# A change to a kernel

A Trainium2 kernel in raw Bass. Each change is traced through the code before it is run; then its result is given, and at the end why.

## The inputs

The reference program's inputs, by name, type and shape:

~~~text
x: float32 [8, 112, 512]
ctx_2048: float32 [8, 375, 512]
L0_attn_W_Q: float32 [16, 128, 512]
L0_attn_W_K: float32 [16, 128, 512]
L0_attn_W_V: float32 [16, 128, 512]
L0_attn_W_O: float32 [16, 512, 128]
L0_xattn_Wq: float32 [512, 512]
L0_xattn_Wg: float32 [512, 512]
L0_xattn_bg: float32 [512]
L0_xattn_Wkv: float32 [1024, 512]
L0_xattn_Wo: float32 [512, 512]
L0_ffn_router_weight: float32 [8, 512]
L0_ffn_router_bias: float32 [8]
L0_ffn_gate_up_proj: float32 [8, 512, 1024]
L0_ffn_gate_up_proj_bias: float32 [8, 1024]
L0_ffn_down_proj: float32 [8, 512, 512]
L0_ffn_down_proj_bias: float32 [8, 512]
~~~

## The kernel

This version passes the check below. Parts that the changes do not touch are left out, as marked.

~~~python
from contextlib import ExitStack
import concourse.bass as bass
from concourse import mybir
ALU = mybir.AluOpType
ACT = mybir.ActivationFunctionType
AX = mybir.AxisListType
F32 = mybir.dt.float32
F32R = mybir.dt.float32r
U32 = mybir.dt.uint32
P = 128
LN_EPS, DEN_EPS = 1e-5, 1e-6
ALPHA, LIMIT = 1.702, 7.0
CAP = 288
# ... lines 14 to 18 left out
def decoder_layer(nc: bass.Bass, t: dict, out: bass.AP):
    NB, S, D = t["x"].shape
    T = NB * S
    KC = D // P
    NP_ = t["w_qkv"].shape[0]
    E = P
    HALF = T // 2
    NT = T // P
# ... lines 27 to 29 left out
    NE = t["w_gu"].shape[0]
# ... lines 31 to 38 left out
    with ExitStack() as ctx:
# ... lines 40 to 48 left out
        before = sb("before", [P, P])
# ... lines 50 to 93 left out
        banks = [ctx.enter_context(nc.psum_tensor(f"bank{i}", [P, 512], F32)) for i in range(8)]
# ... lines 95 to 117 left out
        def bits(ap):
            return ap.bitcast(F32)
# ... lines 120 to 169 left out
        row = f("row", 32112, NT, L)
        x2T = f("x2T", 37104, 2, KC, P)
        raw_dnb = f("raw_dnb", 38128, D)
        dn_b = [one("dnb_hi", 42352, D), one("dnb_lo", 38128, D)]
        scoreT = [one(f"scoreT{i}", 19968 + i * T, T) for i in range(2)]
        GU_AT, DN_AT = (10752, 38768), (26112, 19968)
        w_gu = [r(f"w_gu{s}", a, (KC, 2 * D)) for s, a in enumerate(GU_AT)]
        raw_gu = [raw_of(f"raw_gu{s}", a, (KC, 2 * D)) for s, a in enumerate(GU_AT)]
        w_dn = [r(f"w_dn{s}", a, (KC, D)) for s, a in enumerate(DN_AT)]
        raw_dn = [raw_of(f"raw_dn{s}", a, (KC, D)) for s, a in enumerate(DN_AT)]
        xg = [f(f"xg{s}", 46960 + 1536 * s, 3, D) for s in range(3)]
        meta = f("meta", 35760, 3, NE, NE + 1)
        x_g = [r(f"x_g{s}", a, (KC, CAP)) for s, a in enumerate((3584, 36208))]
        hT = [r(f"hT{s}", 5888 + 2304 * s, (KC, CAP)) for s in range(2)]
        y = f("y", 24064, 4, D)
        cols = f("cols", 18944, P)
        id_f = f("id_f", 19072, 3)
        id_n = f("id_n", 19080, 3, NT)
        sel = one("sel", 38768, 3 * T).rearrange("p (k t) -> p k t", k=3)
        y7 = one("y7", 41456, 6 * D).rearrange("p (a k d) -> p a k d", a=2, k=3)
        unused = f("unused", 44528, 2, D)
        gl = f("gl", 32112, 2, CAP)
        sg = f("sg", 32688, 2, CAP)
        up = f("up", 33264, 2, CAP)
        pr = f("pr", 33840, 2, CAP)
        hh = f("hh", 34416, 2, CAP)
        in_const = sem("in_const")
        in_late = sem("in_late")
        in_x = [sem(f"in_xt{k}") for k in range(KC)]
        in_acc = sem("in_acc")
        in_w0 = [sem(f"in_w0{i}") for i in range(KC + 2)]
        in_w = [sem(f"in_w{j}") for j in range(3)]
        in_wo = sem("in_wo")
        in_kv = [sem(f"in_kv{j}") for j in range(2)]
        in_c = [sem(f"in_c{j}") for j in range(2)]
        in_wq, in_wg, in_wxo = sem("in_wq"), sem("in_wg"), sem("in_wxo")
        in_dnb = sem("in_dnb")
        in_gu = [sem(f"in_gu{s}") for s in range(2)]
        in_dn = [sem(f"in_dn{s}") for s in range(2)]
        in_xg = [sem(f"in_xg{j}") for j in range(3)]
        in_last = [sem(f"in_last{s}") for s in range(2)]
        in_more = sem("in_more")
        in_meta = sem("in_meta")
        in_fin = [sem(f"in_fin{n}") for n in range(NT)]
        blank_out = sem("blank_out")
        base_out = sem("base_out")
        row_out = sem("row_out")
        add_done = sem("add_done")
        out_done = sem("out_done")
        names = """made x_hi x_lo w0_hi w0_lo w_hi w_lo wo_hi wo_lo q_mm v_mm qk_out v_out s_mm masked
            neg_max_ok exp_ok inv_ok prob_ok pt_mm pt_out z_mm z_hi z_lo o_mm o_add kv_hi kv_lo c_hi c_lo phi_ok
            ones_col sum_mm sum_out mv_ok ve_ok rs_ok ln_ok t_hi q2_phi wx_hi wx_lo
# ... lines 222 to 228 stand in the diff
        def wo_needs(n):
            return min(NB, -(-(n + 1) * P // S))
        def late_order():
            for n in range(CT):
                yield "ck", n, (1, 0)[(2 * n) % 2]
                yield "cv", n, (1, 0)[(2 * n + 1) % 2]
            for n in range(NT):
                yield "o", n, (1, 0)[n % 2]
            rest = [("ck", 3), ("cv", 3), ("t0", 0), ("t0", 1), ("ck", 4), ("t0", 2), ("t0", 3), ("cv", 4), ("t0", 4),
                    ("ck", 5), ("t0", 5), ("t0", 6), ("cv", 5)]
            rest += [("q", j) for j in range(2 * KC)] + [("g", j) for j in range(2 * KC)]
            for b, chunks in enumerate(CHUNKS):
                rest += [("num", 2 * b), ("num", 2 * b + 1)]
                for i, n in enumerate(chunks):
                    rest += [("ck", n)] + [("turn", b)] * (i == 0) + [("cv", n)]
                    rest += [("wo", b - 1)] * (i == 0 and b > 0)
            for b in range(4, 7):
                rest += [("num", 2 * b), ("num", 2 * b + 1), ("ck", b + 17), ("turn", b), ("cv", b + 17)]
                rest += [("wo", b - 1)]
            rest += [("num", 14), ("num", 15), ("turn", 7), ("wo", 6)]
            for i, (what, n) in enumerate(rest):
                yield what, n, (2, 3, 0, 1)[i % 4]
        def route_order():
            steps = []
            for n in range(5):
                steps += [("t1", n), ("rt", n)] + ([("rk", n)] if n < 4 else [])
            for i, (what, n) in enumerate(steps):
                yield what, n, 6 + i % 2
            last = [("rk", 4), ("st", 0), ("t1", 5), ("rt", 5), ("t1", 6), ("rk", 5), ("rt", 6), ("db", 0), ("rk", 6),
                    ("cnt", 0), ("db", 1), ("db", 2), ("st", 1), ("db", 3), ("db", 4), ("db", 5), ("db", 6)]
            for i, (what, n) in enumerate(last):
                yield what, n, (6, 4, 5, 7)[i % 4]
        place, times = {}, [0] * 8
        for what, n, k in [*late_order(), *route_order()]:
            times[k] += 1
            place[what, n] = (k, times[k])
        LAST = list(times)
        def bank(what, n):
            return banks[place[what, n][0]]
        def ready(what, n):
            k, turn = place[what, n]
            return full[k], turn
        def done(what, n):
            k, turn = place[what, n]
            return free[k], turn
        block = ctx.enter_context(nc.Block())
        WX = {"wq": 1, "wxo": 2, "wg": 3}
        HALVES = ((0, 4), (4, NT))
        PASSES = ((0, 0), (0, 1), (1, 0))
        def products(mm_out, lhs, rhs, n):
            for k in range(n):
                for i, (a, b) in enumerate(PASSES):
                    last = nc.tensor.matmul(mm_out, lhs(a, k), rhs(b, k), start=(k == 0 and i == 0),
                                            stop=(k == n - 1 and i == 2))
            return last
        FIRST = ((0, 1, 0, 1), (1, 2, 0, 1), *((0, 2, k, k + 1) for k in range(1, KC)), (2, 3, 0, KC))
        SPLITS = {0: ((3,), (), (), (), ()), 1: ((), (), (), (0,), (1, 2, 3))}
        def splits_at(e, q):
            if e + 1 == NE:
                return ()
            return SPLITS[e][q] if e in SPLITS else (q,) if q < KC else ()
        def gather_bank(e, k):
            return 4 + (3 * e + k) % 2 if e or k < 2 else 0
        def y_bank(e, k):
            return 6 + k if k < 2 else 4 + (e + 1) % 2
# ... lines 294 to 300 stand in the diff
            return NT + 3 + FIN.index(n)
        def x_rows_of(row0, rows):
            return x_rows[bass.ds(row0, rows), :]
        @block.sync
        def _(sp):
            for k in range(KC):
                sp.dma_start(raw_x[:, k, :], t["x_t"][:, k, :]).then_inc(in_x[k], 16)
                for i, (j0, j1, k0, k1) in enumerate(FIRST):
                    if i < 2 and k == 0 or i == k + 1 and k:
                        sp.dma_start(raw_w[:, j0:j1, k], t["w_qkv"][0, :, j0:j1, k]).then_inc(in_w0[i], 16)
            sp.dma_start(raw_w[:, 2], t["w_qkv"][0, :, 2]).then_inc(in_w0[KC + 1], 16)
            for dst, src in ((ident[:, :], "ident"), (causal[:, :], "causal"), (blocks[:, 0:P], "blocks"),
                             (iota[:, :], "iota"), (gate_b[:, :], "gate_b"), (rt_b[:, :], "rt_b"),
                             (rt_w[:, :, :], "rt_w"), (gu_b[:, :, :], "gu_b")):
                sp.dma_start(dst, t[src]).then_inc(in_const, 16)
            sp.dma_start(raw_o, t["w_o"][0]).then_inc(in_wo, 16)
            sp.dma_start(acc, t["x"].rearrange("b s d -> (b s) d").rearrange("(n p) d -> p n d", p=P)).then_inc(in_acc, 16)
            for dst, src in ((before[:, :], "before"), (all_ones[:, :], "all_ones")):
                sp.dma_start(dst, t[src]).then_inc(in_late, 16)
            def blank_out_of(i):
                rows = x_rows.rearrange("(g n v p) l -> g v p n l", p=P, v=3, n=NE)
                sp.dma_start(rows[i // 3, i % 3], blank[:, i % 3, :].unsqueeze(1).to_broadcast([P, NE, L]))\
                    .then_inc(blank_out, 16)
            def last_batch(p):
                sp.wait_ge(m["v_out"], 4 * (p + 1))
                for n in range(NT):
                    sp.dma_start(V[PART * n:PART * (n + 1), p % 2, NT, :], V[S:P, p % 2, n, :])\
                        .then_inc(in_last[p % 2], 16)
            def weights_in(p):
                for j in range(3):
                    if p == 1:
                        sp.wait_ge(m["w0_lo"], len(FIRST))
                    else:
                        sp.wait_ge(m["w_lo"], 3 * (p - 2) + j + 1)
                    sp.dma_start(raw_w[:, j], t["w_qkv"][p, :, j]).then_inc(in_w[j], 16)
            weights_in(1)
            for p in range(1, NP_):
                if p == 1:
                    sp.wait_ge(m["made"], 3)
                    sp.dma_start(y_acc[T:T + DUMP, :].rearrange("(v p) d -> p v d", p=P), blank[:, :, 0:D])\
                        .then_inc(base_out, 16)
                for i in range(2 * p - 2, min(2 * p, BLANKS)):
                    blank_out_of(i)
                if p in (3, 4):
                    sp.dma_start(raw_c[p - 3], t["ctx_t"][p - 3]).then_inc(in_c[p - 3], 16)
                if p + 1 < NP_:
                    weights_in(p + 1)
                last_batch(p - 1)
                sp.wait_ge(m["wo_lo"], p)
                sp.dma_start(raw_o, t["w_o"][p]).then_inc(in_wo, 16)
            sp.wait_ge(m["w_lo"], 3 * (NP_ - 1))
            sp.wait_ge(m["v_mm"], 4 * (NP_ - 1))
# ... lines 353 to 391 left out
            for e in range(NE):
                if e + 3 < NE:
                    sp.wait_ge(m["xg_mm"], 3 * (e + 1))
                    rows_in(xg[e % 3], (e + 3) * ROWS, in_xg[e % 3])
                if e + 2 < NE:
                    sp.wait_ge(m["gu_mm"], KC * (e + 1))
# ... lines 398 to 427 left out
            for n in FIN:
                if n + 1 < NT:
                    sp.wait_ge(m["fin_ok"], FIN_DONE.index(n) + 1)
# ... lines 431 to 435 left out
        def _(pool):
# ... lines 437 to 445 left out
                    .then_inc(m["rs_ok"], 1)
            def scatter(n):
                pool.wait_ge(m["slot_ok"], n + 2)
                pool.wait_ge(m["score_ok"], n + 1)
                if n == 0:
                    pool.wait_ge(blank_out, 16 * BLANKS)
                for j in range(2):
                    nc.gpsimd.indirect_dma_start(x_rows, bass.IndirectOffsetOnAxis(ap=slot_u[:, n, j:j + 1], axis=0),
                                                 row[:, n, :], None, bounds_check=NE * ROWS - 1, oob_is_err=True)\
                        .then_inc(row_out, 16)
            inverse_std(0, 0, 4, 1)
            inverse_std(0, 4, NT, 2)
            inverse_std(1, 0, 1, 3)
            for n in range(1, 5):
                inverse_std(1, n, n + 1, n + 3)
                scatter(n - 1)
            inverse_std(1, 5, 6, 8)
            scatter(4)
            inverse_std(1, 6, 7, 9)
            scatter(5)
            scatter(6)
            def gated(c, q):
                n = KC * c + q
                pool.wait_ge(m["sg_ok"], n + 1)
                if not (isinstance(c, int) and n < 2):
                    pool.wait_ge(m["hh_ok"], n - 1)
                nc.gpsimd.tensor_tensor(pr[:, q % 2], gl[:, q % 2], sg[:, q % 2], ALU.mult)\
                    .then_inc(m["pr_ok"], 1)
            def step():
                nc.gpsimd.tensor_tensor(tick[:, :], half[:, 0:1], half[:, 1:2], ALU.mult)
                pool.drain()
            def add_rows(c, number, slot):
                later = not isinstance(c, int)
                if later or c:
                    pool.wait_ge(add_done, 48 * (c - 1 if later else c))
                    if later:
                        step()
                for k, (p0, rows) in enumerate(PIECES):
                    pool.wait_ge(m["y_out"], 3 * c + k + 1)
                    if later:
                        step()
                    nc.gpsimd.indirect_dma_start(
                        y_acc, bass.IndirectOffsetOnAxis(ap=number(k, rows).bitcast(U32), axis=0),
                        y[0:rows, slot(k), :], None, bounds_check=T + DUMP - 1, oob_is_err=True, compute_op=ALU.add)\
                        .then_inc(add_done, 16)
            for e in range(NE + 1):
                if e < NE:
                    for q in range(KC):
                        gated(e, q)
                if e == 1:
                    pool.wait_ge(base_out, 16 * (NT + 1))
# ... lines 497 to 502 stand in the diff
                with pool.Fori(0, rounds) as j:
                    with pool.Fori(0, NE) as e:
                        c = NE + j * NE + e
                        for q in range(KC):
                            gated(c, q)
                        add_rows(c, lambda k, rows: more_id[0:rows, k:k + 1], lambda k: k)
                        pool.drain()
                pool.wait_ge(add_done, 48 * LAST_E + rounds * (48 * NE))
                step()
                for n in range(NT):
                    pool.wait_ge(in_fin[n], 16)
                pool.dma_start(acc, y_acc[0:T, :].rearrange("(n p) d -> p n d", p=P)).then_inc(add_done, 16)
                pool.wait_ge(add_done, 48 * LAST_E + rounds * (48 * NE) + 16)
                step()
            nc.gpsimd.tensor_tensor(tick[:, :], half[:, 0:1], half[:, 1:2], ALU.mult).then_inc(m["made"], 1)
            for n in FIN:
                inverse_std(2, n, n + 1, turn_of(n))
        @block.tensor
        def _(pe):
            late, route = late_order(), route_order()
            def take(of, what, n):
                assert next(of)[:2] == (what, n), (what, n)
                k, turn = place[what, n]
                if turn > 1:
                    pe.wait_ge(free[k], turn - 1)
                elif k in (4, 5):
                    pe.wait_ge(m["sum_out"], 2 * NB)
                return banks[k]
            def scores(p):
                pe.wait_ge(m["qk_out"], 8 * (p + 1))
                for g in range(4):
                    h, hf, n = g // 2, g % 2, 4 * p + g
                    if n >= 2:
                        pe.wait_ge(m["masked"], n - 1)
                    for j in range(BH):
                        mm = nc.tensor.matmul(banks[2 + g % 2][0:S, j * S:(j + 1) * S],
                                              qT[:, h, (hf * BH + j) * S:(hf * BH + j + 1) * S],
                                              batch_of(kT[:, h], hf * BH + j), start=True, stop=True)
                    mm.then_inc(m["s_mm"], 1)
            def out_tile(mm_out, n):
                return products(mm_out, lambda a, k: zT[:, a, k, n * P:(n + 1) * P], lambda b, k: w_o[:, b, k, :], 2)
            def out_proj(p):
                pe.wait_ge(m["z_lo"], 4 * (p + 1))
                pe.wait_ge(m["wo_lo"], p + 1)
                for n in range(NT):
                    if n == 0:
                        pe.wait_ge(m["v_out"], 4 * min(p + 2, NP_))
                    if n >= 2:
                        pe.wait_ge(m["o_add"], NT * p + n - 1)
                    out_tile(banks[n % 2][:, :], n).then_inc(m["o_mm"], 1)
            def proj_first():
                def part_of(k, j, passes):
                    part, h, hf = j // 4, (j // 2) % 2, j % 2
                    for i in passes:
                        a, b = PASSES[i]
                        mm = nc.tensor.matmul(banks[j][:, half_in(hf)], w_first[:, part, a, k, h * E:(h + 1) * E],
                                              xT[:, b, k, half_of(hf)],
                                              start=(k == 0 and i == 0), stop=(k == KC - 1 and i == 2))
                    if k == KC - 1:
                        mm.then_inc(m["q_mm"], 1)
# ... lines 563 to 591 left out
            def proj_v(p, j):
# ... lines 593 to 602 left out
                for i, n in enumerate(range(2 * j, min(2 * j + 2, NT))):
                    mm = products(banks[(1 + j) % 2][:, i * 256:(i + 1) * 256],
                                  lambda a, k: xT[:, a, k, n * P:(n + 1) * P], lambda b, k: w_v[:, b, k, :], KC)
                mm.then_inc(m["v_mm"], 1)
            def turn_prob(p, g):
# ... lines 608 to 611 left out
                for j in range(BH):
                    mm = nc.tensor.transpose(banks[4 + g % 2][0:S, j * S:(j + 1) * S], prob[0:S, g, j, :],
                                             ident[0:S, 0:S])
                mm.then_inc(m["pt_mm"], 1)
            def values(p, g):
# ... lines 617 to 622 left out
                for j in range(BH):
                    mm = nc.tensor.matmul(banks[6 + g % 2][:, j * S:(j + 1) * S],
                                          V[0:S, p % 2, hf * BH + j, h * E:(h + 1) * E],
                                          probT[0:S, g % 2, j, :], start=True, stop=True)
                mm.then_inc(m["z_mm"], 1)
# ... lines 628 to 644 left out
            def sums(n):
# ... lines 646 to 653 left out
                for g in range(KC):
                    mm = nc.tensor.matmul(banks[4 + g // 2][:, (g % 2) * G1:(g % 2 + 1) * G1],
                                          phi_k[0:CM, n % 3, g * P:(g + 1) * P], v_c[0:CM, n % 3, g, :],
                                          start=(c == 0 and g % 2 == 0), stop=(c == CT - 1), skip_group_check=True)
                mm.then_inc(m["sum_mm"], 1)
            def turn_x1(n):
                pe.wait_ge(m["ln_ok"], n + 1)
                o = take(late, "t0", n)
                for k in range(KC):
                    mm = nc.tensor.transpose(o[:, k * P:(k + 1) * P], acc[:, n, k * P:(k + 1) * P], ident[:, :])
                mm.then_inc(ready("t0", n)[0], 1)
# ... lines 665 to 681 left out
            def attended(b):
                pe.wait_ge(m["q2_phi"], KC if b < BH else 2 * KC)
                pe.wait_ge(m["sum_out"], 2 * (b + 1))
                for i in range(2):
                    o = take(late, "num", 2 * b + i)
                    for j in range(2):
                        g = 2 * i + j
                        mm = nc.tensor.matmul(o[0:S, j * G1:(j + 1) * G1], phi_q[:, g, b * S:(b + 1) * S],
                                              kv_ext[b % 3][:, g, :], start=True, stop=True)
                    mm.then_inc(ready("num", 2 * b + i)[0], 1)
            def turn_atn(b):
# ... lines 693 to 695 left out
                for g in range(KC):
                    mm = nc.tensor.transpose(o[:, g * S:(g + 1) * S], atn[0:S, b % 2, g * P:(g + 1) * P],
                                             ident[0:S, 0:S])
                mm.then_inc(ready("turn", b)[0], 1)
            def cross_out(n, k0=0, k1=KC):
# ... lines 701 to 705 left out
                for k in range(k0, k1):
                    for i, (a, b) in enumerate(PASSES):
                        mm = nc.tensor.matmul(bank("wo", n)[:, :], xT[:, a, k, n * P:(n + 1) * P], w_xo[:, b, k, :],
                                              start=(k == 0 and i == 0), stop=(k == KC - 1 and i == 2))
                if k1 == KC:
                    mm.then_inc(ready("wo", n)[0], 1)
            def turn_x2(n):
# ... lines 713 to 716 left out
                for k in range(KC):
                    mm = nc.tensor.transpose(o[:, k * P:(k + 1) * P], row[:, n, k * P:(k + 1) * P], ident[:, :])
                mm.then_inc(ready("t1", n)[0], 1)
            def router(n):
                pe.wait_ge(*done("t1", n))
                o = take(route, "rt", n)
                for k in range(KC):
                    mm = nc.tensor.matmul(o[:, 0:NE], x2T[:, n % 2, k, :], rt_w[:, k, :],
                                          start=(k == 0), stop=(k == KC - 1))
                mm.then_inc(ready("rt", n)[0], 1)
# ... lines 727 to 740 left out
            def turn_scores(i):
                pe.wait_ge(m["score_ok"], HALVES[i][1])
                o = take(route, "st", i)
                for n in range(*HALVES[i]):
                    j = n - HALVES[i][0]
                    mm = nc.tensor.transpose(o[0:NE, j * P:(j + 1) * P], row[:, n, D:D + NE], ident[:, :])
                mm.then_inc(ready("st", i)[0], 1)
            def down_bias(n):
                pe.wait_ge(*done("st", n // 4))
                if n == 0:
                    pe.wait_ge(m["dnb_lo"], 1)
# ... lines 752 to 878 left out
            def gathered(c, src, k, bk):
                p0, rows = PIECES[k]
                for i in range(KC):
                    mm = nc.tensor.transpose(banks[bk][:, i * P:i * P + rows], src[0:rows, k, i * P:(i + 1) * P],
                                             ident[0:rows, 0:rows])
                mm.then_inc(m["xg_mm"], 1)
            def gather(e, k):
# ... lines 886 to 890 left out
                if i >= 3:
                    pe.wait_ge(m["xg_lo"], i - 1)
                if k == 0 and e >= 3:
                    pe.wait_ge(m["y_out"], 3 * (e - 2))
                gathered(e, xg[e % 3], k, gather_bank(e, k))
            def gate_up_part(c, w, x, q):
                if not (isinstance(c, int) and KC * c + q < 2):
                    pe.wait_ge(m["up_ok"], KC * c + (q - 1))
                for h in range(2):
                    mm = products(banks[2 * h + q % 2][:, 0:CAP],
                                  lambda a, k: w[:, a, k, h * D + q * P:h * D + (q + 1) * P],
                                  lambda b, k: x[:, b, k, :], KC)
                mm.then_inc(m["gu_mm"], 1)
            def gate_up(c, w):
                pe.wait_ge(m["gu_lo"], KC * c + KC)
                pe.wait_ge(m["xg_lo"], 3 * c + 3)
# ... lines 907 to 911 left out
                         lambda b, i: w[:, b, i, :], KC).then_inc(m["dn_mm"], 1)
            def down(e, k):
                if k == 0:
                    pe.wait_ge(m["dn_lo"], e + 1)
                    pe.wait_ge(m["h_lo"], KC * e + KC)
                if e and k < 2:
                    pe.wait_ge(m["y_out"], 3 * (e - 1) + k + 1)
                if k == 2 and e + 2 < NE:
                    pe.wait_ge(m["xg_lo"], 3 * (e + 2) + 2)
                down_piece(w_dn[e % 2], hT[e % 2], k, y_bank(e, k))
            for k in range(6):
                pe.wait_ge(free[k], LAST[k])
            for k in range(3):
                gather(0, k)
            for e in range(NE):
                pe.wait_ge(m["gu_lo"], KC * e + KC)
                pe.wait_ge(m["xg_lo"], 3 * e + 3)
                for q in range(KC):
                    gate_up_part(e, w_gu[e % 2], x_g[e % 2], q)
                    if e == 0 and q + 1 < KC:
                        gather(1, q)
                    if q and e and e + 1 < NE:
                        gather(e + 1, q - 1)
                if e == 0:
                    for k in range(6, 8):
                        pe.wait_ge(free[k], LAST[k])
                else:
                    for k in range(3):
                        down(e - 1, k)
            for k in range(3):
                down(NE - 1, k)
            pe.wait_ge(m["more_ok"], 1)
            rounds = pe.value_load(more_i[0:1, 0:1], min_val=0, max_val=ROUNDS - 1)
            with pe.If(rounds > 0):
                with pe.Fori(0, rounds) as j:
                    with pe.Fori(0, NE) as e:
                        c = NE + j * NE + e
                        pe.wait_ge(m["lo7_ok"], 3)
                        pe.wait_ge(m["y_out"], 3 * c)
                        pe.wait_ge(in_more, (j * NE + e) * 144 + 144)
                        gathered(c, xg[0], 0, 4)
                        gathered(c, xg[0], 1, 5)
                        gathered(c, xg[0], 2, 6)
                        gate_up(c, w_gu[0])
                        pe.wait_ge(m["dn_lo"], c + 1)
                        pe.wait_ge(m["h_lo"], KC * c + KC)
                        down_piece(w_dn[0], hT[0], 0, 6)
                        down_piece(w_dn[0], hT[0], 1, 7)
                        pe.wait_ge(m["y_out"], 3 * c + 1)
                        down_piece(w_dn[0], hT[0], 2, 6)
            def combine(n, ks):
                o = banks[SUM_BANK[n]][:, :]
# ... lines 964 to 970 stand in the diff
            pe.wait_ge(m["up_ok"], KC * NE)
# ... lines 972 to 977 stand in the diff
            combine(0, (2,))
            combine(1, (2,))
            for n in range(2, NT):
                combine(n, (0, 1, 2))
        @block.scalar
        def _(act):
            def split_hi(dst, src):
                return nc.scalar.copy(dst, src)
            def w0_high(i):
                j0, j1, k0, k1 = FIRST[i]
                act.wait_ge(in_w0[i], 16)
                split_hi(w_first[:, j0:j1, 0, k0:k1], raw_w[:, j0:j1, k0:k1]).then_inc(m["w0_hi"], 1)
            def w_high(p, j):
                act.wait_ge(in_w[j], 16 * p)
                if p >= 2:
                    act.wait_ge(m["v_mm"], 4 * (p - 1))
                split_hi(w_qkv[p % 2][j][:, 0], raw_w[:, j]).then_inc(m["w_hi"], 1)
            def wo_high(p):
                act.wait_ge(in_wo, 16 * (p + 1))
                if p >= 1:
                    act.wait_ge(m["o_mm"], NT * p)
                split_hi(w_o[:, 0], raw_o).then_inc(m["wo_hi"], 1)
            def qk_evac(p, j):
                part, h, hf = j // 4, (j // 2) % 2, j % 2
                act.wait_ge(m["q_mm"], 8 * p + j + 1)
                if p >= 1:
                    act.wait_ge(m["s_mm"], 4 * p)
                src = banks[(1 + j) % 2] if p else banks[j]
                if part:
                    done_ = nc.scalar.copy(kT[:, h, half_of(hf)], src[:, half_in(hf)])
                else:
                    n0, n1 = WIDE[hf] // P, WIDE[hf + 1] // P
                    own, last = tokens_of(src[:, half_in(hf)])
                    own_q, last_q = batches_of(qT[:, h])
                    nc.scalar.copy(own_q[:, n0:n1], own)
                    done_ = nc.scalar.copy(last_q[:, n0:n1], last)
                done_.then_inc(m["qk_out"], 1)
            def exps(p):
                for g in range(4):
                    act.wait_ge(m["neg_max_ok"], 4 * p + g + 1)
                    if g == 0 and p >= 1:
                        act.wait_ge(m["inv_ok"], p)
                    for j in range(BH):
                        i = g * BH + j
                        e = nc.scalar.activation(prob[0:S, g, j, :], prob[0:S, g, j, :], ACT.Exp,
                                                 bias=neg_max[0:S, i:i + 1], scale=-1.0,
                                                 accum_out=exp_sum[0:S, i:i + 1])
                    e.then_inc(m["exp_ok"], 1)
            def z_high(p, g):
                act.wait_ge(m["z_mm"], 4 * p + g + 1)
                if p >= 1:
                    act.wait_ge(m["o_mm"], NT * p)
# ... lines 1030 to 1077 left out
            def scores_high(i):
                n0, n1 = HALVES[i]
                act.wait_ge(*ready("st", i))
                nc.scalar.copy(scoreT[0][0:NE, n0 * P:n1 * P], bank("st", i)[0:NE, 0:(n1 - n0) * P])\
                    .then_inc(m["st_hi"], 1)
# ... lines 1083 to 1144 left out
            split_hi(dn_b[0][0:NE, :], raw_dnb[0:NE, :]).then_inc(m["dnb_hi"], 1)
# ... lines 1146 to 1183 left out
            def gathered_high(c, k, bk, x):
                p0, rows = PIECES[k]
                act.wait_ge(m["xg_mm"], 3 * c + k + 1)
                nc.scalar.copy(x[:, 0, :, p0:p0 + rows],
                               banks[bk][:, :].rearrange("p (i c) -> p i c", i=KC)[:, :, 0:rows]).then_inc(m["xg_hi"], 1)
# ... lines 1189 to 1199 left out
            def scaled(c, k, bk, slot, weight):
                p0, rows = PIECES[k]
                act.wait_ge(m["dn_mm"], 3 * c + (k + 1))
                nc.scalar.activation(y[0:rows, slot, :], banks[bk][0:rows, :], ACT.Copy, scale=weight)\
                    .then_inc(m["y_out"], 1)
# ... lines 1205 to 1242 left out
            for k, (p0, rows) in enumerate(PIECES):
                act.wait_ge(m["dn_mm"], 3 * LAST_E + (k + 1))
                nc.scalar.activation(y7[0:rows, 0, k, :], banks[y_bank(LAST_E, k)][0:rows, :], ACT.Copy,
                                     scale=meta[0:rows, k, LAST_E, LAST_E:NE]).then_inc(m["y_out"], 1)
# ... lines 1247 to 1262 left out
            def last_sums(n):
                i = FIN_ACT.index(n)
                act.wait_ge(m["c_add"], n + 1)
                nc.scalar.activation(unused[:, 0], acc[:, n, :], ACT.Copy, accum_out=fsum[:, i:i + 1])\
                    .then_inc(m["fsum_ok"], 1)
                act.wait_ge(m["fsum_ok"], i + 1)
                nc.scalar.activation(unused[:, 1], acc[:, n, :], ACT.Square, bias=fsum[:, i:i + 1], scale=-float(D),
                                     accum_out=fsq[:, i:i + 1]).then_inc(m["fsq_ok"], 1)
            def last_norm(n):
                act.wait_ge(m["fb_ok"], FIN_DONE.index(n) + 1)
                nc.scalar.activation(acc[:, n, :], acc[:, n, :], ACT.Identity, bias=fbias[:, n:n + 1],
                                     scale=ln_rs[:, 2, n:n + 1]).then_inc(m["fin_ok"], 1)
# ... lines 1275 to 1284 left out
        def _(dve):
            def split_lo(dst, src, hi):
                return nc.vector.tensor_tensor(dst, src, bits(hi), ALU.subtract)
# ... lines 1288 to 1511 left out
            def scores_low(i):
                n0, n1 = HALVES[i]
                dve.wait_ge(m["st_hi"], i + 1)
# ... lines 1515 to 1631 left out
            dve.wait_ge(m["dnb_hi"], 1)
            split_lo(dn_b[1][0:NE, :], raw_dnb[0:NE, :], dn_b[0][0:NE, :]).then_inc(m["dnb_lo"], 1)
# ... lines 1634 to 1712 left out
            def gathered_low(c, k, bk, x):
                p0, rows = PIECES[k]
                dve.wait_ge(m["xg_hi"], 3 * c + k + 1)
                split_lo(x[:, 1, :, p0:p0 + rows],
                         banks[bk][:, :].rearrange("p (i c) -> p i c", i=KC)[:, :, 0:rows],
                         x[:, 0, :, p0:p0 + rows]).then_inc(m["xg_lo"], 1)
# ... lines 1719 to 1721 left out
            def clamp(c, q, bias):
                n = KC * c + q
                later = not (isinstance(c, int) and n < 2)
                dve.wait_ge(m["gu_mm"], n + 1)
# ... lines 1726 to 1741 left out
            def gather_low(e, k):
                gathered_low(e, k, gather_bank(e, k), x_g[e % 2])
            for k in range(3):
                gather_low(0, k)
            bias_add(5)
            bias_add(6)
            for k in range(3):
                gu_low(1, 1, k)
            dve.wait_ge(m["gub_ok"], 1)
            for e in range(NE):
                more = e + 1 < NE
                for q in range(KC):
                    clamp(e, q, gu_b[:, e])
                    if e == 0 and q:
                        gather_low(1, q - 1)
                    if q:
                        hidden(e, q - 1)
                    for k in splits_at(e, q):
                        gu_low(e + 1, (e + 1) % 2, k)
                    if q >= 2 and e and more:
                        gather_low(e + 1, q - 2)
                    if q:
                        h_low(e, q - 1, hT[e % 2])
                    if q == 1 and not more:
                        dn_low(e, e % 2)
                hidden(e, KC - 1)
                if e and more:
                    gather_low(e + 1, 2)
                h_low(e, KC - 1, hT[e % 2])
                for k in splits_at(e, KC):
                    gu_low(e + 1, (e + 1) % 2, k)
                if more:
                    dn_low(e, e % 2)
            def select(k):
                rows = HELD[k]
                nc.vector.tensor_copy(id_f[0:rows, k:k + 1], meta[0:rows, k, LAST_E, NE:NE + 1].bitcast(U32))\
                    .then_inc(m["sel_ok"], 1)
                dve.wait_ge(m["sel_ok"], 3 * k + 1)
                nc.vector.tensor_scalar(id_n[0:rows, k, :], iota[0:rows, 0:NT], -float(P), id_f[0:rows, k:k + 1],
                                        ALU.mult, ALU.add).then_inc(m["sel_ok"], 1)
                dve.wait_ge(m["sel_ok"], 3 * k + 2)
                every = [rows, NT, P]
                nc.vector.tensor_tensor(sel[0:rows, k, :].rearrange("p (n c) -> p n c", n=NT),
                                        cols[0:rows, :].unsqueeze(1).to_broadcast(every),
                                        id_n[0:rows, k, :].unsqueeze(2).to_broadcast(every), ALU.is_equal)\
                    .then_inc(m["sel_ok"], 1)
            def last_low(k):
                rows = PIECES[k][1]
                dst = y7[0:rows, 1, k, :] if k < 2 else y7[rows:2 * rows, 0, k, :]
                dve.wait_ge(m["y_out"], 3 * LAST_E + k + 1)
                nc.vector.scalar_tensor_tensor(dst, banks[y_bank(LAST_E, k)][0:rows, :],
                                               meta[0:rows, k, LAST_E, LAST_E:NE], bits(y7[0:rows, 0, k, :]),
# ... lines 1794 to 1805 stand in the diff
                    with dve.Fori(0, NE) as e:
                        c = NE + j * NE + e
                        for k in range(KC):
                            gu_low(c, 0, k)
                        dn_low(c, 0)
                        dve.wait_ge(in_more, (j * NE + e) * 144 + 144)
                        nc.vector.tensor_scalar(more_b[:, KC:2 * KC], more_b[:, KC:2 * KC], 1.0, None, ALU.add)\
                            .then_inc(m["moreb_ok"], 1)
                        dve.wait_ge(m["moreb_ok"], (j * NE + e) + 1)
                        for k in range(3):
                            gathered_low(c, k, 4 + k, x_g[0])
                        for q in range(KC):
                            clamp(c, q, more_b)
                            hidden(c, q)
                            h_low(c, q, hT[0])
                        dve.drain()
            def last_add(n):
                dve.wait_ge(m["c_mm"], n + 1)
                dve.wait_ge(in_fin[n], 16)
                nc.vector.tensor_tensor(acc[:, n, :], acc[:, n, :], banks[SUM_BANK[n]][:, :], ALU.add)\
                    .then_inc(m["c_add"], 1)
            def last_stats(n):
                i = 2 * NT + n // 2
                dve.wait_ge(m["c_add"], n + 1)
                dve.wait_ge(m["mv_ok"], 4 * NT)
# ... lines 1831 to 1836 stand in the diff
            def last_bias(n):
                dve.wait_ge(m["rs_ok"], turn_of(n))
                if n in FIN_ACT:
                    i = FIN_ACT.index(n)
                    mean, scale = fsum[:, i:i + 1], -1.0 / D
                else:
                    mean, scale = ln_mv[:, 2, n, 0:1], -1.0
                nc.vector.scalar_tensor_tensor(fbias[:, n:n + 1], mean, scale, ln_rs[:, 2, n:n + 1], ALU.mult, ALU.mult)\
                    .then_inc(m["fb_ok"], 1)
            def summed_eps(n):
                i = FIN_ACT.index(n)
                dve.wait_ge(m["fsq_ok"], i + 1)
                nc.vector.tensor_scalar(ln_ve[:, 2, n:n + 1], fsq[:, i:i + 1], float(D) ** -3, LN_EPS,
                                        ALU.mult, ALU.add).then_inc(m["ve_ok"], 1)
            last_add(0)
            last_stats(0)
            last_add(1)
            last_add(2)
            last_stats(2)
            last_bias(0)
            last_add(3)
            summed_eps(1)
            last_bias(2)
            last_add(4)
            last_stats(4)
            last_bias(1)
            last_add(5)
            summed_eps(3)
            last_bias(4)
# ... lines 1866 to 1874 stand in the diff
    import numpy as np
    import concourse.bacc as _bacc
    from concourse.bass_utils import run_bass_kernel_spmd as _run
    def arr(a):
        return np.asarray(a)
    NB, S, D = x.shape
    T, KC = NB * S, D // P
    H = L0_attn_W_Q.shape[0]
    def cols(w, parts=KC):
        return arr(w).T.reshape(parts, P, -1).transpose(1, 0, 2)
    def pairs(w):
        return arr(w).reshape(H // 2, 2 * P, KC, P).transpose(0, 3, 2, 1)
    gu = arr(L0_ffn_gate_up_proj)
    NE = gu.shape[0]
    gub = arr(L0_ffn_gate_up_proj_bias).reshape(NE, D, 2)
    causal = np.where(np.arange(S)[None, :] > np.arange(P)[:, None], np.float32(NEG), np.float32(0))
    blocks = (np.arange(P)[:, None] // 32 == np.arange(P)[None, :] // 32).astype(np.float32)
    arrays = {
        "x": arr(x),
        "x_t": cols(arr(x).reshape(T, D)),
        "w_qkv": np.stack([pairs(L0_attn_W_Q), pairs(L0_attn_W_K), pairs(L0_attn_W_V)], 2),
        "w_o": arr(L0_attn_W_O).reshape(H // 2, 2, D, P).transpose(0, 3, 1, 2),
        "ctx_t": arr(ctx_2048).transpose(0, 2, 1).reshape(NB, KC, P, -1).transpose(0, 2, 1, 3),
        "w_kv": cols(L0_xattn_Wkv),
        "w_x3": np.stack([cols(L0_xattn_Wq), cols(L0_xattn_Wg), cols(L0_xattn_Wo)]),
        "gate_b": arr(L0_xattn_bg).reshape(KC, P).T,
        "rt_w": cols(L0_ffn_router_weight),
        "rt_b": np.broadcast_to(arr(L0_ffn_router_bias), (P, NE)),
        "w_gu": np.concatenate([gu[:, :, 0::2], gu[:, :, 1::2]], 2).reshape(NE, KC, P, -1).transpose(0, 2, 1, 3),
        "gu_b": np.concatenate([gub[:, :, 0].reshape(NE, KC, P), gub[:, :, 1].reshape(NE, KC, P)], 1).transpose(2, 0, 1),
        "w_down": arr(L0_ffn_down_proj).reshape(NE, KC, P, D).transpose(0, 2, 1, 3),
        "dn_b": arr(L0_ffn_down_proj_bias),
        "ident": np.eye(P, dtype=np.float32),
        "causal": causal,
        "blocks": blocks,
        "iota_c": np.broadcast_to(np.arange(CAP, dtype=np.float32), (P, CAP)),
        "before": np.triu(np.ones((P, P), np.float32), 1),
        "all_ones": np.ones((P, P), np.float32),
        "iota": np.broadcast_to(np.arange(NE, dtype=np.float32), (P, NE)),
    }
    nc = _bacc.Bacc("TRN2", target_bir_lowering=False, num_devices=1)
    feed, args = {}, {}
    for name, a in arrays.items():
        a = np.ascontiguousarray(a)
        feed[f"in_{name}_dram"] = a
        args[name] = nc.dram_tensor(f"in_{name}_dram", a.shape, mybir.dt.from_np(a.dtype), kind="ExternalInput").ap()
    out = nc.dram_tensor("out_0_dram", (NB, S, D), F32, kind="ExternalOutput").ap()
    decoder_layer(nc, args, out)
    res = _run(nc, [feed], core_ids=[0])
    return res.results[0]["out_0_dram"]
~~~

## The check

Each version is built for the chip and then run in the instruction-level simulator with its race detector on. The run must end, and the outputs must be finite and agree with the reference within bounds. A version can fail by a data race, a semaphore race, a deadlock, NaN or inf, wrong values, a read of memory that it has not written, or a refusal by the build. The simulator fills memory that was never written with NaN and refuses most reads of bytes that still belong to an earlier tile.

## Change 1, to the kernel above

~~~diff
--- before.py
+++ after.py
@@ -222,7 +222,7 @@
             rz_ok a_hi a_lo row_ok pick_ok topd_ok chosen_ok csum_ok
             tw_ok put_ok slot_ok score_ok more_ok gub_ok gate_ok
             gu_hi gu_lo gu_mm gl_ok up_ok sg_ok pr_ok hh_ok h_hi h_lo dn_hi dn_lo dn_mm
-            xg_mm xg_hi xg_lo y_out sel_ok lo7_ok c_mm c_add fsum_ok fsq_ok fb_ok fin_ok dnb_hi dnb_lo st_hi moreb_ok""".split()
+            xg_mm xg_hi xg_lo y_out sel_ok lo7_ok c_mm c_add fsum_ok fsq_ok fb_ok fin_ok dnb_hi dnb_lo st_hi moreb_ok rest_set""".split()
         m = {n: sem(n) for n in names}
         full = [sem(f"bank_full{k}") for k in range(8)]
         free = [sem(f"bank_free{k}") for k in range(8)]
@@ -294,7 +294,7 @@
         LAST_E = NE - 1
         HELD = (P, P, 2 * (CAP - 2 * P))
         SUM_BANK = (0, 1, 2, 3, 5, 6, 7)
-        FIN = (0, 2, 1, 4, 3, 6, 5)
+        FIN = (0, 2, 1, 4, 3, 5, 6)
         FIN_ACT = (1, 3, 5)
         FIN_DONE = (0, 2, 1, 4, 3, 5)
         def turn_of(n):
@@ -497,6 +497,9 @@
                     pool.wait_ge(in_meta, 64)
                 if e and e < NE:
                     add_rows(e - 1, lambda k, rows: meta[0:rows, k, e - 1, NE:NE + 1], lambda k: (3 * (e - 1) + k) % 4)
+            pool.wait_ge(m["gu_mm"], KC * NE)
+            for rest in (sel[HELD[2]:P, 2, :], y7[HELD[2]:P, 0, 2, :]):
+                nc.gpsimd.memset(rest, 0.0).then_inc(m["rest_set"], 1)
             pool.wait_ge(m["more_ok"], 1)
             rounds = pool.value_load(more_i[0:1, 0:1], min_val=0, max_val=ROUNDS - 1)
             with pool.If(rounds > 0):
@@ -964,7 +967,7 @@
                 for k in ks:
                     both = range(2) if k < 2 else range(1)
                     for a in both:
-                        mm = nc.tensor.matmul(o, sel[0:HELD[k], k, n * P:(n + 1) * P], y7[0:HELD[k], a, k, :],
+                        mm = nc.tensor.matmul(o, sel[:, k, n * P:(n + 1) * P], y7[:, a, k, :],
                                               start=(k == 0 and a == 0), stop=(k == 2))
                 if k == 2:
                     mm.then_inc(m["c_mm"], 1)
@@ -972,6 +975,7 @@
             pe.wait_ge(m["made"], 5)
             pe.wait_ge(m["sel_ok"], 9)
             pe.wait_ge(m["lo7_ok"], 2)
+            pe.wait_ge(m["rest_set"], 2)
             combine(0, (0, 1))
             combine(1, (0, 1))
             pe.wait_ge(m["lo7_ok"], 3)
@@ -1794,12 +1798,10 @@
                                                ALU.mult, ALU.subtract).then_inc(m["lo7_ok"], 1)
             dve.wait_ge(in_late, 16 * 3)
             dve.wait_ge(in_meta, 64)
-            select(0)
-            last_low(0)
-            select(1)
-            last_low(1)
-            select(2)
-            last_low(2)
+            for k in range(3):
+                select(k)
+            for k in range(3):
+                last_low(k)
             rounds = dve.value_load(more_i[0:1, 0:1], min_val=0, max_val=ROUNDS - 1)
             with dve.If(rounds > 0):
                 with dve.Fori(0, rounds) as j:
@@ -1831,6 +1833,8 @@
                 nc.vector.bn_stats(ln_st[:, n, :], acc[:, n, :]).then_inc(m["mv_ok"], 1)
                 dve.wait_ge(m["mv_ok"], 2 * i + 1)
                 nc.vector.bn_aggr(ln_mv[:, 2, n, :], ln_st[:, n, :]).then_inc(m["mv_ok"], 1)
+                if n + 1 == NT:
+                    summed_eps(5)
                 dve.wait_ge(m["mv_ok"], 2 * i + 2)
                 nc.vector.tensor_scalar(ln_ve[:, 2, n:n + 1], ln_mv[:, 2, n:n + 1, 1], LN_EPS, None, ALU.add)\
                     .then_inc(m["ve_ok"], 1)
@@ -1866,9 +1870,8 @@
             last_add(6)
             last_stats(6)
             last_bias(3)
-            summed_eps(5)
+            last_bias(5)
             normalise(2, 6, turn_of(6), acc[:, 6, :], "ln_ok")
-            last_bias(5)
 def kernel(x, ctx_2048, L0_attn_W_Q, L0_attn_W_K, L0_attn_W_V, L0_attn_W_O, L0_xattn_Wq, L0_xattn_Wg, L0_xattn_bg,
            L0_xattn_Wkv, L0_xattn_Wo, L0_ffn_router_weight, L0_ffn_router_bias, L0_ffn_gate_up_proj,
            L0_ffn_gate_up_proj_bias, L0_ffn_down_proj, L0_ffn_down_proj_bias):
~~~

### Trace

1. The hunks in order.
 - `names`: one more semaphore, `rest_set`.
 - `FIN` becomes (0, 2, 1, 4, 3, 5, 6). This changes `turn_of`, the Pool loop over `FIN` and the output loop on sync.
 - Pool: a wait on `gu_mm`, then two memsets, of `sel[64:128, 2, :]` and `y7[64:128, 0, 2, :]`.
 - `combine`: operands span all 128 partitions for every k.
 - PE: a wait `rest_set >= 2` before `combine(0, (0, 1))`.
 - Vector: three `select`, then three `last_low`, instead of alternating.
 - `last_stats(6)`: calls `summed_eps(5)` between `bn_aggr` and its own `ve_ok` increment.
 - Vector tail: `last_bias(5)` now precedes `normalise(2, 6, ...)`, and the old `summed_eps(5)` call is gone.

2. Sizes. `CAP - 2 * P` = 32, so `HELD` = (128, 128, 64). The table `SUM_BANK` has seven entries, so NT = 7 and T = 896. `sel` starts at 38768 with 3 * 896 = 2688 elements and ends at 41456, exactly where `y7` starts. With D = 512, `y7` has 3072 elements and ends at 44528, where `unused` starts. `w_gu[1]` starts at 38768 and holds high and low parts of 4 * 1024 elements, so it ends at 46960, where `xg0` starts. Both memset targets lie inside `w_gu[1]`.

3. Can the memsets overwrite weights still in use? With NE = 8 (the names `y7` and `lo7_ok` mark expert 7 as the last), `LAST_E` uses slot 1. Its last reader is `gate_up_part(7, ..., 3)`, whose `gu_mm` increment makes the count 4 * 7 + 4 = 32. The Pool line is `pool.wait_ge(m["gu_mm"], KC * NE)`, which is 32. In the TensorE page of the Trainium skill, matmuls complete in program order, so 32 means that all earlier reads of the slot are over. PE had also waited for `gu_lo` at KC * 8 before expert 7, so the split writes into that slot, and the raw bytes they read, are behind it. The extra rounds use `w_gu[0]` and `xg[0]`, at 10752..18944 and from 46960. Nothing refills slot 1 through a printed line. Closed by the new wait.

4. Do the memsets collide with the new contents? `select(2)` writes `sel[0:64, 2, :]`. ScalarE writes `y7[0:32, 0, 2, :]` and `last_low(2)` writes `y7[32:64, 0, 2, :]`. The memsets cover partitions 64 to 127 only. The other k and a planes occupy other columns. No byte is shared, so no order between Pool, Vector and Scalar is needed there.

5. Is every byte that the widened matmul reads written? For k = 0 and 1, `0:HELD[k]` was already 0:128, so nothing changes. For k = 2, `both = range(1)`, so only a = 0 is read. `sel` has 0..63 from `select(2)` (`sel_ok >= 9`) and 64..127 from the first memset. `y7` has 0..31 from ScalarE, 32..63 from `last_low(2)` (`lo7_ok >= 3`), and 64..127 from the second. `last_low(2)` first waits `y_out` at 3 * 7 + 3 = 24, so the ScalarE write is behind `lo7_ok`. The two Pool increments give `rest_set` = 2, and PE waits for exactly 2 before any combine. The added rows contribute 0 * 0 = 0. The plane a = 1, k = 2 is never read.

6. Are the memsets legal? The target is SBUF, which Pool may write, and it starts at partition 64. `bits(y7[...])` shows that `y7` is not plainly F32, so the memset likely writes a float32r view. The definition of `one` is left out, and the Trainium skill does not say whether Pool's memset takes float32r. Zero has the same bits in both types, so the value is sound; a refusal by the builder remains a residual risk without a printed line behind it.

7. Can the new waits form a cycle? Before the `gu_mm` wait, Pool has finished issuing `gated(7, 3)` and `add_rows(6)`. PE reaches `gu_mm` = 32 through `up_ok`, `gu_lo` and `xg_lo`, none of which needs a Pool instruction after that wait. PE's `rest_set` wait follows its rounds block; Pool's memsets precede its rounds block. No cycle.

8. The `select` reordering. `sel_ok` still goes 3k + 1, 3k + 2, 3k + 3 for k = 0, 1, 2, giving 9. Are `select(1)` and `select(2)` now too early for slot 1? Vector's `clamp(7, 3)` waited `gu_mm >= 32` before all of them. `select` reads `meta` and `cols`, guarded by `in_meta` and `in_late` ahead of the loop, and `iota`, which is loaded with `in_const`. `last_low` counts 1, 2, 3 as before, and nothing in `select` needs a `last_low`. It only delays `lo7_ok`.

9. The `ve_ok` turns. Nine `inverse_std` calls precede the tail, so `turn_of` starts at 7 + 3 = 10. Vector increments: tile 0 gives 10, tile 2 gives 11, tile 1 gives 12, tile 4 gives 13, tile 3 gives 14. Inside `last_stats(6)`, `summed_eps(5)` now gives 15 and tile 6's own add gives 16. New `FIN` gives `turn_of(5)` = 15 and `turn_of(6)` = 16. They agree, and Pool takes 5 before 6. `last_bias(5)` then needs `rs_ok` 15 and `normalise` gets 16. `fb_ok` order is 0, 2, 1, 4, 3, 5, equal to `FIN_DONE`.

10. `mv_ok` inside `last_stats(6)`. i = 14 + 3 = 17; `bn_stats` makes 35, `bn_aggr` makes 36, and the wait for 36 follows `summed_eps(5)`, which writes `ln_ve[:, 2, 5]` and touches no `mv_ok`. The wait before tile 6's read is kept.

11. Can `summed_eps(5)` block Vector? It waits `fsq_ok >= 3`, from `last_sums(5)` on ScalarE, which needs `c_add >= 6`, given by `last_add(5)` earlier. The danger is ScalarE's order: `last_norm(3)` waits `fb_ok >= 5`, which now comes after `summed_eps(5)`. If ScalarE issued `last_norm(3)` before `last_sums(5)`, both engines would stop. The call order there is left out. Running `last_norm(4)` needs `fb_ok` 4, from `last_bias(4)`, which still precedes `last_add(6)`, so it blocks nothing. Only a `last_sums(5)` placed behind `last_norm(3)` would deadlock, and no printed line shows that.

12. Output on sync. For 5 it waits `fin_ok >= 6`, and the last trip is now n = 6, whose branch is left out. `last_norm(5)` depends on `fb_ok` 6, which Vector issues before `normalise`. Nothing in Vector waits for an output DMA in the printed tail, so the swap makes no cycle.

13. Weighing. Values, turns and memory ownership all close. Two residual risks remain, both in left-out lines: the unseen ScalarE order of step 11 and the dtype in step 6. The riskiest new access is the read of `sel[64:128, 2, :]` and `y7[64:128, 0, 2, :]` by PE; it is closed by `pe.wait_ge(m["rest_set"], 2)` together with the Pool wait on `gu_mm` at 32. The forecast is that the version passes.

Verdict before the run: it passes the check (chance of passing: 77 in 100).

### Result

The version was refused by the build.

~~~text
AssertionError: memset: ap has dtype dt.float32r, which MEMSET cannot write (the compiler back end fails NEFF generation with NCC_IXCG864, an ISA check); memset a float32 bitcast of the access pattern instead, ap.bitcast(dt.float32), which fills it with the constant's float32 bits (a float32r matmul truncates the low 12 mantissa bits of whatever the tile holds)
  line 1925, in kernel: decoder_layer(nc, args, out)
  line 435, in decoder_layer: @block.gpsimd
  line 502, in _: nc.gpsimd.memset(rest, 0.0).then_inc(m["rest_set"], 1)
~~~

## Trying a fix

Step 6 of the trace already found this fault. The message names `dt.float32r` at line 502, `nc.gpsimd.memset(rest, 0.0)`, which covers the slices of both `sel` and `y7`. The repair can supply a float32 view there, as the message puts it; the printed helper `bits` gives one, and the matmul operands stay unchanged.

~~~diff
--- before.py
+++ after.py
@@ -500,5 +500,5 @@
             pool.wait_ge(m["gu_mm"], KC * NE)
             for rest in (sel[HELD[2]:P, 2, :], y7[HELD[2]:P, 0, 2, :]):
-                nc.gpsimd.memset(rest, 0.0).then_inc(m["rest_set"], 1)
+                nc.gpsimd.memset(bits(rest), 0.0).then_inc(m["rest_set"], 1)
             pool.wait_ge(m["more_ok"], 1)
             rounds = pool.value_load(more_i[0:1, 0:1], min_val=0, max_val=ROUNDS - 1)
~~~

`bits(rest)` keeps the same bytes and presents them as float32, the form the message asks for. Zero has the same bits under either type, so the widened matmuls still add zeros, and no semaphore count moves. The refusal came before any simulation, so a second fault may be hidden: ScalarE's left-out order of `last_sums(5)` and `last_norm(3)` could deadlock with the moved `summed_eps(5)`. That risk is moderate; a pass is likelier. Chance of passing: 80 in 100.

The patched version failed with a data race.

~~~text
RaceCondition: Serialization hazard (Pool instruction with Q7 core 0 writing SBUF partitions 64-79 then Pool instruction with Q7 core 4 writing SBUF partitions 64-79): the earlier instruction is Pool instruction #87 and engine Pool is only synchronized with Pool instructions through #82 when the current instruction issues; two Q7 cores both reading, or both writing, the same 16 SBUF partitions at the same time can corrupt data and hang the Pool engine (seen on trn2 hardware). Make the Pool engine wait for the earlier instruction's completion before it issues the current one.
Earlier instruction:
I-785 :  PL Memset out=[dt.float32@y7_122_set+197632:[[3072, 64], [1, 512]]] mode=Const constant=0  update:S[rest_set]++1
Current instruction:
[cut]
~~~

### A second try, on top of the first

The run shows that the first fault is gone: the message prints a float32 `Memset` of `y7`. A race that the refusal hid now shows. This memset, Pool instruction #87, starts at partition 64, so core 0 writes partitions 64-79. The current instruction is cut, but its core 4 writes the same partitions, so it starts at partition 0. Without extra rounds the next printed Pool compute instruction is the likely one, the write of `tick[:, :]` that increments `made`. The `more_ok` wait and `value_load` between them do not wait for `rest_set`, and Pool is synchronized only through #82. The change's memsets set this off. Pool must know both memsets complete, by a wait or an explicit drain. A wait directly after the loop covers both memsets and stands before the rounds branch, so `gated` in the extra rounds is protected as well.

~~~diff
--- before.py
+++ after.py
@@ -501,4 +501,5 @@
             for rest in (sel[HELD[2]:P, 2, :], y7[HELD[2]:P, 0, 2, :]):
                 nc.gpsimd.memset(bits(rest), 0.0).then_inc(m["rest_set"], 1)
+            pool.wait_ge(m["rest_set"], 2)
             pool.wait_ge(m["more_ok"], 1)
             rounds = pool.value_load(more_i[0:1, 0:1], min_val=0, max_val=ROUNDS - 1)
~~~

Only the two memsets increment `rest_set`, and both are issued before the wait, so 2 is reached and nothing circular arises. Every later Pool instruction then follows both writes. The first memset drew no report against the earlier `gated` products, which suggests that pair is ordered. Still open is whether the left-out ScalarE order lets `summed_eps(5)` finish before `last_bias(5)` and the swapped output order. A pass is likelier than not. Chance of passing: 80 in 100.

The patched version passed the check.

The run confirms both fixes together: the build accepts the float32 fills, and no race is reported. The patched version was not run on a chip. The patch cures the Pool hazard by waiting for completion. It gives up overlap of the fills with the later Pool work. A wait just before each following Pool compute write, `gated` in the rounds and the `tick` write, would also do. Naming `tick` rests partly on its left-out definition.

## Why change 1 failed

The first rule comes from the build's own message: MEMSET does not take this type, whatever bits the constant has. Before the change no printed Pool memset touched `sel` or `y7`, and `combine` read only `0:HELD[k]`, so no fill was needed.

The runs showed a second fault behind it. The GPSIMD page of the Trainium skill says that one Pool instruction does not hold back the next, since each Q7 core goes on when its own share is done. The cores are counted from the operand's start partition, so a fill that starts at 64 and an operand that starts at 0 put two different cores on the same partitions. The printed `gated` calls take whole-tile operands, which give each core the same partitions every time. The fills brought in a different start with no wait behind them.

On a chip. The build refuses this version, so no program exists and nothing reaches a chip.

The trace in hindsight. Step 6 reached the deciding place and let it go. It argued that zero has equal bits in both types. That settles the value, not whether the instruction may be encoded with that type. It called refusal a risk "without a printed line behind it", and step 13 ranked it as residual.

The printed code gave more weight to it. `last_low` wraps the high part in `bits(...)`, and `split_lo` does the same with `bits(hi)`, so the kernel separates float32r tiles from their float32 views. `combine` feeds `sel` and `y7` straight to matmuls, and the new memset is given the tile with no `bits`.

Step 4 compared bytes between Pool, Vector and ScalarE, but not the fills with Pool's own next instructions. Step 6 noted the start at partition 64 and drew nothing from it for the cores. Step 7 placed the fills before the rounds block and looked only for a cycle. Step 13 then counted two residual risks, and this hazard between Pool instructions was a third.

The sizes of step 2 and the counts in steps 5, 9 and 10 hold on a recount. The ScalarE order left open in step 11 caused no deadlock in the passing run.

To carry over. When a change adds a memset, check the dtype of the access pattern against what MEMSET can write, separately from whether the constant has the right bits.
